# Query-major score pass: the mask for the second query tile moved from a TensorE identity matmul to a masked VectorE reduction

A Trainium2 kernel in raw Bass, reviewed for correctness before it was run.

## The reference

~~~python
import numpy as np
import jax
import jax.numpy as jnp
def _softmax(x, axis=-1):
    return jax.nn.softmax(x, axis=axis)
def _gelu(x):
    return jax.nn.gelu(x, approximate=True)
def _silu(x):
    return jax.nn.silu(x)
def _sigmoid(x):
    return jax.nn.sigmoid(x)
def _layernorm(x, axis=-1, eps=1e-05):
    m = jnp.mean(x, axis=axis, keepdims=True)
    v = jnp.var(x, axis=axis, keepdims=True)
    return (x - m) / jnp.sqrt(v + eps)
def _scatter_add(tgt, idx, src, axis=0):
    return tgt.at[idx].add(src)
def _segment_sum(src, seg, n):
    return jax.ops.segment_sum(src, seg, n)
kernel_name = 'mk_decoder_postln_d1_seqx_r4_727fcc'
def setup_inputs(seed: int=0):
    np.random.seed(seed)
    _w = jnp.asarray
    def _rec_inputs():
        import jax
        import jax.numpy as jnp
        _rk = jax.random.key(seed)
        x = -0.0002928 + 1 * jax.random.normal(jax.random.fold_in(_rk, 1), (8, 256, 256), jnp.float32)
        _lenS = 256 - jax.random.randint(jax.random.fold_in(_rk, 7), (8,), 0, max(1, 256 // 4) + 1, jnp.int32)
        _lenS2 = 256 - jax.random.randint(jax.random.fold_in(_rk, 8), (8,), 0, max(1, 256 // 4) + 1, jnp.int32)
        _ctx_1024P = jax.random.normal(jax.random.fold_in(_rk, 11), (8, 16, 256), jnp.float32)
        _ctx_1024c = jax.random.dirichlet(jax.random.fold_in(_rk, 511), 0.3 * jnp.ones((16,), jnp.float32), (8, 256))
        _ctx_1024t = jnp.einsum('bsk,bkd->bsd', _ctx_1024c, _ctx_1024P)
        _ctx_1024t = _ctx_1024t * jax.lax.rsqrt(jnp.mean(jnp.square(_ctx_1024t)) + 1e-12) * 0.953939
        ctx_1024 = -1.39393e-06 + 0.999914 * (_ctx_1024t + 0.3 * jax.random.normal(jax.random.fold_in(_rk, 611), (8, 256, 256), jnp.float32))
        return (x, ctx_1024)
    x, ctx_1024 = _rec_inputs()
    def _L0_attn_setup():
        import jax, jax.numpy as jnp
        import numpy as np
        B, T, D = (2, 512, 256)
        H, W = (16, 64)
        HD = D // H
        key = jax.random.key(seed)
        ks = jax.random.split(key, 5)
        s = 0.02
        return {'x': jax.random.normal(ks[0], (B, T, D), dtype=jnp.float32), 'Wqkv': jax.random.normal(ks[1], (3 * D, D), dtype=jnp.float32) * s, 'bqkv': jax.random.normal(ks[2], (3 * D,), dtype=jnp.float32) * s, 'Wo': jax.random.normal(ks[3], (D, D), dtype=jnp.float32) * s, 'bo': jax.random.normal(ks[4], (D,), dtype=jnp.float32) * s}
    _L0_attn_all = _L0_attn_setup()
    _L0_attn_in = {k: v for k, v in _L0_attn_all.items() if k in ('Wqkv', 'bqkv', 'Wo', 'bo')}
    del _L0_attn_all
    def _L0_xattn_setup():
        import jax, jax.numpy as jnp
        import numpy as np
        NUM_HEADS = 16
        EMBED = 256
        ATTN = 256
        HEAD_DIM = ATTN // NUM_HEADS
        NEG = -2.0 ** 32 + 1.0
        LN_EPS = 1e-05
        def _layer_norm(x, gamma, beta):
            mu = jnp.mean(x, axis=-1, keepdims=True)
            var = jnp.mean(jnp.square(x - mu), axis=-1, keepdims=True)
            return (x - mu) * jax.lax.rsqrt(var + LN_EPS) * gamma + beta
        key = jax.random.key(seed)
        ks = jax.random.split(key, 12)
        B, S = (2, 512)
        scale_in = 1.0 / np.sqrt(EMBED)
        return {'query': jax.random.normal(ks[0], (B, S, EMBED), jnp.float32), 'key': jax.random.normal(ks[1], (B, S, EMBED), jnp.float32), 'value': jax.random.normal(ks[2], (B, S, EMBED), jnp.float32), 'Wq': jax.random.normal(ks[3], (EMBED, ATTN), jnp.float32) * scale_in, 'bq': jnp.zeros((ATTN,), jnp.float32), 'Wk': jax.random.normal(ks[4], (EMBED, ATTN), jnp.float32) * scale_in, 'bk': jnp.zeros((ATTN,), jnp.float32), 'Wv': jax.random.normal(ks[5], (EMBED, ATTN), jnp.float32) * scale_in, 'bv': jnp.zeros((ATTN,), jnp.float32), 'gamma': jnp.ones((ATTN,), jnp.float32), 'beta': jnp.zeros((ATTN,), jnp.float32)}
    _L0_xattn_all = _L0_xattn_setup()
    _L0_xattn_in = {k: v for k, v in _L0_xattn_all.items() if k in ('Wq', 'bq', 'Wk', 'bk', 'Wv', 'bv', 'gamma', 'beta')}
    del _L0_xattn_all
    def _L0_ffn_setup():
        import jax, jax.numpy as jnp
        import numpy as np
        NUM_GROUPS = 2
        EXPERT_CAPACITY = 160
        NUM_SELECTED = 2
        key = jax.random.key(seed)
        k1, k2, k3, k4 = jax.random.split(key, 4)
        B, S, H, E, F = (4, 512, 256, 8, 1024)
        return {'input_emb': jax.random.normal(k1, (B, S, H), dtype=jnp.float32), 'w_router': jax.random.normal(k2, (H, E), dtype=jnp.float32) * 0.02, 'wi': jax.random.normal(k3, (E, H, F), dtype=jnp.float32) * 0.02, 'wo': jax.random.normal(k4, (E, F, H), dtype=jnp.float32) * 0.02}
    _L0_ffn_all = _L0_ffn_setup()
    _L0_ffn_in = {k: v for k, v in _L0_ffn_all.items() if k in ('w_router', 'wi', 'wo')}
    del _L0_ffn_all
    return {'x': x, 'ctx_1024': ctx_1024, 'L0_attn_Wqkv': _L0_attn_in['Wqkv'], 'L0_attn_bqkv': _L0_attn_in['bqkv'], 'L0_attn_Wo': _L0_attn_in['Wo'], 'L0_attn_bo': _L0_attn_in['bo'], 'L0_xattn_Wq': _L0_xattn_in['Wq'], 'L0_xattn_bq': _L0_xattn_in['bq'], 'L0_xattn_Wk': _L0_xattn_in['Wk'], 'L0_xattn_bk': _L0_xattn_in['bk'], 'L0_xattn_Wv': _L0_xattn_in['Wv'], 'L0_xattn_bv': _L0_xattn_in['bv'], 'L0_xattn_gamma': _L0_xattn_in['gamma'], 'L0_xattn_beta': _L0_xattn_in['beta'], 'L0_ffn_w_router': _L0_ffn_in['w_router'], 'L0_ffn_wi': _L0_ffn_in['wi'], 'L0_ffn_wo': _L0_ffn_in['wo']}
def reference(x, ctx_1024, L0_attn_Wqkv, L0_attn_bqkv, L0_attn_Wo, L0_attn_bo, L0_xattn_Wq, L0_xattn_bq, L0_xattn_Wk, L0_xattn_bk, L0_xattn_Wv, L0_xattn_bv, L0_xattn_gamma, L0_xattn_beta, L0_ffn_w_router, L0_ffn_wi, L0_ffn_wo):
    import jax
    import jax.numpy as jnp
    def _L0_attn_ref(x, Wqkv, bqkv, Wo, bo):
        import jax, jax.numpy as jnp
        import numpy as np
        B, T, D = (2, 512, 256)
        H, W = (16, 64)
        HD = D // H
        b, t, d = x.shape
        qkv = x @ Wqkv.T + bqkv
        qkv = qkv.reshape(b, t, 3, H, HD)
        q = jnp.transpose(qkv[:, :, 0], (0, 2, 1, 3))
        k = jnp.transpose(qkv[:, :, 1], (0, 2, 1, 3))
        v = jnp.transpose(qkv[:, :, 2], (0, 2, 1, 3))
        scores = jnp.einsum('bhid,bhjd->bhij', q, k) / jnp.sqrt(jnp.float32(HD))
        i = jnp.arange(t)[:, None]
        j = jnp.arange(t)[None, :]
        mask = (j <= i) & (j >= i - (W - 1))
        scores = jnp.where(mask, scores, -jnp.inf)
        probs = jax.nn.softmax(scores, axis=-1)
        y = jnp.einsum('bhij,bhjd->bhid', probs, v)
        y = jnp.transpose(y, (0, 2, 1, 3)).reshape(b, t, d)
        return y @ Wo.T + bo
    def _L0_xattn_ref(query, key, value, Wq, bq, Wk, bk, Wv, bv, gamma, beta):
        import jax, jax.numpy as jnp
        import numpy as np
        NUM_HEADS = 16
        EMBED = 256
        ATTN = 256
        HEAD_DIM = ATTN // NUM_HEADS
        NEG = -2.0 ** 32 + 1.0
        LN_EPS = 1e-05
        def _layer_norm(x, gamma, beta):
            mu = jnp.mean(x, axis=-1, keepdims=True)
            var = jnp.mean(jnp.square(x - mu), axis=-1, keepdims=True)
            return (x - mu) * jax.lax.rsqrt(var + LN_EPS) * gamma + beta
        B, S, _ = query.shape
        H, D = (NUM_HEADS, HEAD_DIM)
        q = jax.nn.relu(query @ Wq + bq)
        k = jax.nn.relu(key @ Wk + bk)
        v = jax.nn.relu(value @ Wv + bv)
        qh = q.reshape(B, S, H, D)
        kh = k.reshape(B, S, H, D)
        vh = v.reshape(B, S, H, D)
        scores = jnp.einsum('bqhd,bkhd->bhqk', qh, kh) / jnp.sqrt(jnp.float32(D))
        causal = jnp.tril(jnp.ones((S, S), jnp.bool_))
        scores = jnp.where(causal[None, None], scores, jnp.float32(NEG))
        probs = jax.nn.softmax(scores, axis=-1)
        out = jnp.einsum('bhqk,bkhd->bqhd', probs, vh).reshape(B, S, H * D)
        out = out + q
        return _layer_norm(out, gamma, beta)
    def _L0_ffn_ref(input_emb, w_router, wi, wo):
        import jax, jax.numpy as jnp
        import numpy as np
        NUM_GROUPS = 2
        EXPERT_CAPACITY = 160
        NUM_SELECTED = 2
        B, S, H = input_emb.shape
        E = w_router.shape[1]
        G = NUM_GROUPS
        T = B * S // G
        C = EXPERT_CAPACITY
        K = NUM_SELECTED
        x = input_emb.reshape(G, T, H)
        router_logits = jnp.einsum('gth,he->gte', x.astype(jnp.float32), w_router.astype(jnp.float32))
        router_probs = jax.nn.softmax(router_logits, axis=-1)
        gate, idx = jax.lax.top_k(router_probs, K)
        mask = jax.nn.one_hot(idx, E, dtype=jnp.float32)
        mask_kt = jnp.swapaxes(mask, 1, 2).reshape(G, K * T, E)
        pos = jnp.cumsum(mask_kt, axis=1) * mask_kt - 1.0
        pos = jnp.swapaxes(pos.reshape(G, K, T, E), 1, 2)
        disp_k = jax.nn.one_hot(pos, C, dtype=jnp.float32) * mask[..., None]
        dispatch = disp_k.sum(axis=2)
        combine = jnp.einsum('gtk,gtkec->gtec', gate, disp_k)
        expert_in = jnp.einsum('gtec,gth->egch', dispatch, x)
        h = jax.nn.relu(jnp.einsum('egch,ehf->egcf', expert_in, wi))
        expert_out = jnp.einsum('egcf,efh->egch', h, wo)
        y = jnp.einsum('gtec,egch->gth', combine, expert_out)
        return y.reshape(B, S, H)
    x = _layernorm(x + _L0_attn_ref(x, L0_attn_Wqkv, L0_attn_bqkv, L0_attn_Wo, L0_attn_bo), axis=-1)
    x = _layernorm(x + _L0_xattn_ref(x, ctx_1024, ctx_1024, L0_xattn_Wq, L0_xattn_bq, L0_xattn_Wk, L0_xattn_bk, L0_xattn_Wv, L0_xattn_bv, L0_xattn_gamma, L0_xattn_beta), axis=-1)
    x = _layernorm(x + _L0_ffn_ref(x, L0_ffn_w_router, L0_ffn_wi, L0_ffn_wo), axis=-1)
    return x
_drawn_inputs = setup_inputs
def setup_inputs(seed=0):
    import zlib
    import numpy as np
    out = dict(_drawn_inputs(seed))
    spreads = {'L0_xattn_bq': (0.0, 0.1),
     'L0_xattn_bk': (0.0, 2.0),
     'L0_xattn_bv': (0.0, 0.1),
     'L0_xattn_gamma': (1.0, 0.2),
     'L0_xattn_beta': (0.0, 0.1)}
    factors = {'L0_attn_bqkv': 5.039}
    for name, (base, spread) in spreads.items():
        noise = np.random.default_rng([zlib.crc32(name.encode()), seed]).standard_normal(out[name].shape)
        drawn = base * np.exp(spread * noise) if base else spread * noise
        out[name] = jnp.asarray(drawn.astype(out[name].dtype))
    for name, factor in factors.items():
        out[name] = (out[name] * factor).astype(out[name].dtype)
    return out
~~~

## The kernel before

This version passed the check below.

Parts that the change does not touch are left out, as marked.

~~~python
from contextlib import ExitStack
import concourse.bass as bass
from concourse import mybir
F32 = mybir.dt.float32
BF16 = mybir.dt.bfloat16
U32 = mybir.dt.uint32
ALU = mybir.AluOpType
ACT = mybir.ActivationFunctionType
AX = mybir.AxisListType.X
P = 128
B, T, D = 8, 256, 256
H, HD, WIN = 16, 16, 64
C = D // P
HC = H // C
QT = T // P
NT = B * QT
G = H // 4
Q_SLOTS = (0, 1, 0, 1, 2, 0)
K_SLOTS = (0, 0, 1, 1, 0, 2)
SIDE = len(Q_SLOTS) * 16
KR = 6 * HD
MR = 3
KEYS0 = {"s": 192, "c": 256}
JOBS = 3 * G
E, TOPK, CAP, F = 8, 2, 160, 1024
GROUPS = 2
GB = B // GROUPS
GT = NT // GROUPS
FC = F // P
REST = CAP - P
ZW = 2 * D // 8
NG = E * TOPK * GT
ROW = D + 4
TOKENS = NT * P
NO_TOKEN = 1e9
ID, GATE, ID4 = D, D + 1, D + 2
BAD = 4096.0
NEG = -3.0e38
EPS = 1e-5
UNITS = [("s", 0), ("s", 1), ("s", 2), ("s", 3), ("c", 0), ("s", 4), ("c", 1), ("s", 5), ("c", 2), ("s", 6), ("c", 3), ("s", 7),
         ("c", 4), ("c", 5), ("c", 6), ("c", 7)]
UNIT_OF = {u: k for k, u in enumerate(UNITS)}
PAIRS = 4
TOK = 3
X1S = 4
WSLOTS = 4
XES = 5
X_SLOT = (0, 1, 2, 3, 0, 1, 2, 0)
X_TURN = (1, 1, 1, 1, 2, 2, 2, 3)
X_BEFORE = {4: 0, 5: 1, 6: 2, 7: 4}
LOADS = ((-20, 0), (-17.3, 1), (-16, 2), (-5, 3), (-4, 4), (2, 5), (6, 6), (14, 7), (22, 8), (26, 9))
PASSES = [(e, 0) for e in range(E)] + [(e, 1) for e in reversed(range(E))]
def first_slot(k):
    return JOBS * k + (2 if k >= 4 else 0)
def in_order():
# ... lines 56 to 58 left out
    for k, (layer, b) in enumerate(UNITS):
# ... lines 60 to 69 left out
        else:
# ... lines 71 to 73 left out
            for at, name in ((-19, "KC"), (-18, "CK"), (late - 11.5, "XC"), (late - 10.2, "QC"), (late - 9.2, "SC"), (late - 6, "XA"), (10, "VC"),
                             (33.3, "FQ"), (34.4, "R1"), (35.2, "L1"), (37, "R2"), (37.7, "L2")):
                add(n0 + at, name, k)
            for at, name in ((38.4, "XS"), (38.5, "XR"), (40, "RT")) if b == B - 1 else ((39.4, "XS"), (39.5, "XR"), (40.9, "RT")):
                add(n0 + at, name, k)
        for j in range(JOBS):
            add(n0 + j, "N", k, j)
# ... lines 81 to 86 left out
        add(n0 + 32.9, "YB", k)
    for at, i in LOADS:
        add(at, "LD", i)
    for n in range(GROUPS):
        end = first_slot(UNIT_OF[("c", (n + 1) * GB - 1)]) + 41
        for at, name in ((0, "GA"), (1, "GP"), (2, "GC"), (3, "GD")):
            add(end + at, name, n)
        for i in range(TOPK * GT):
            add(end + 3.1 + 0.75 * i, "GS", n, i)
# ... lines 96 to 112 left out
    for c in range(GB):
        add(begin[E] + 4.2 + 0.1 * c, "FL", 0, c)
        for at, name in ((2.6, "FM"), (2.8, "FR"), (4.5, "FF"), (4.6, "FN"), (4.9, "FS")):
            add(begin[E + 1 + c] + at, name, 0, c)
        add(begin[-1] + 1.6 + 0.01 * c, "FL", 1, c)
        for at, name in ((0, "FM"), (0.1, "FR"), (1.3, "FF"), (1.4, "FN"), (1.5, "FS")):
            add(begin[-1] + 2 + c + at, name, 1, c)
    return [seg[2:] for seg in sorted(plan)]
PLAN = in_order()
WORK_SEGS = ("QS", "KS", "VS", "KC", "XC", "QC", "VC", "FQ", "XR", "RT", "MT", "YA", "YB", "Y2", "WO", "GP", "XT", "H0", "H1", "H2", "EY")
WB = 3
WORK_TURN = {seg[0:2]: (i % WB, i // WB) for i, seg in enumerate(seg for seg in PLAN if seg[0] in WORK_SEGS)}
def weights_of(i):
    e = i if i < E else 2 * WSLOTS + 3 - i
    return e, e % WSLOTS
def weight_turn(e, n):
    return 1 if e < WSLOTS and n == 0 else 2 if e >= WSLOTS else 3
def attention_and_experts(nc: bass.Bass, a, out):
    with ExitStack() as ctx:
        def sb(name, shape, dt=F32):
            return ctx.enter_context(nc.sbuf_tensor(name, shape, dt))
        def sem(name):
            return ctx.enter_context(nc.semaphore(name))
        def sems(name, n):
            return [sem(f"{name}{i}") for i in range(n)]
        work = [ctx.enter_context(nc.psum_tensor(f"work{i}", [P, 512], F32)) for i in range(WB)]
        nat = [ctx.enter_context(nc.psum_tensor(f"nat{i}", [P, 512], F32)) for i in range(2)]
        byk = [ctx.enter_context(nc.psum_tensor(f"byk{i}", [P, 512], F32)) for i in range(2)]
        pv = ctx.enter_context(nc.psum_tensor("pv", [P, 512], F32))
        ident = sb("ident", [P, P])
        identb = sb("identb", [P, P], BF16)
        causal_q = sb("causal_q", [P, 1, P], BF16)
        window_q = sb("window_q", [P, 1, P], BF16)
        window_q1 = sb("window_q1", [P, 1, 192], BF16)
        causal_k = sb("causal_k", [P, 1, P], BF16)
        window_k0 = sb("window_k0", [P, 1, 192], BF16)
        window_k1 = sb("window_k1", [P, 1, P], BF16)
        mq0 = {"s": window_q, "c": causal_q}
        mq1 = {"s": window_q1, "c": causal_q}
        mk0 = {"s": window_k0, "c": causal_k}
        mk1 = {"s": window_k1, "c": causal_k}
        ws = sb("ws", [P, C, 3 * D])
        woT = sb("woT", [P, C, D])
        wc = {n: sb(f"w{n}_c", [P, C, D]) for n in "qkv"}
        bias = sb("bias", [P, 4 * C])
        rows = sb("rows", [P, 5, D])
        bv = {"s": rows[:, 0, :], "c": rows[:, 1, :]}
        bo, gamma, beta = (rows[:, i, :] for i in (2, 3, 4))
        wr = sb("wr", [P, C, 8])
        xres = sb("xres", [P, NT, ROW])
        xT = sb("xT", [P, TOK, C, T])
        cT = sb("cT", [P, TOK, C, T])
        fq = sb("fq", [P, X1S, C, T])
        fk = sb("fk", [P, C, T])
        resq = sb("resq", [P, C, T])
        res_sk = sb("res_sk", [P, C, T])
        resk = sb("resk", [P, C, T])
        parts = {k: sb(f"parts_{k}", [P, 2, 3, C, T], BF16) for k in "qk"}
        PAIR_U = H * T
        arena = sb("arena", [P, PAIRS * PAIR_U])
        stack = {}
        for i in range(PAIRS):
            for n, side in enumerate("qk"):
                at = i * PAIR_U + n * PAIR_U // 2
                stack[side, i] = arena[:, at:at + PAIR_U // 2].bitcast(BF16).rearrange("p (h t) -> p h t", h=H)
        vone = {layer: sb(f"v_{layer}", [P, 2, QT, H, 32]) for layer in "sc"}
        negm = sb("negm", [P, 2, QT, H])
        rm = sb("rm", [P, QT, H])
        mp = sb("mp", [P, 2, QT, P], BF16)
# ... lines 182 to 218 left out
        def flat(tile, names):
            return tile[tuple([slice(None)] * len(tile.shape))].rearrange(f"p {names} -> p ({names})")
        no_rows = flat(fq, "s c t")[:, X1S * C * T - 4 * ROW:]
        wi, wo = [], []
        for i in range(WSLOTS):
            at = i * PAIR_U
            wi.append(arena[:, at:at + C * F].rearrange("p (c n) -> p c n", c=C))
            wo.append(arena[:, at + C * F:at + PAIR_U].rearrange("p (c n) -> p c n", c=FC))
        hT = [flat(xT, "s c t")[:, 0:FC * CAP].rearrange("p (f t) -> p f t", f=FC), flat(ws, "c n")[:, 0:FC * CAP].rearrange("p (f t) -> p f t", f=FC)]
        xe = [flat(vone["s"], "s t h d")[:, i * 2 * ROW:(i + 1) * 2 * ROW].rearrange("p (t d) -> p t d", t=2) for i in range(3)]
# ... lines 229 to 235 left out
        x_dram = nc.dram_tensor("expert_x", [E * GROUPS * CAP, ROW], F32).ap()
        y_dram = nc.dram_tensor("token_y", [TOKENS + P + P // 4, D], F32).ap()
# ... lines 238 to 289 left out
        def _(sp):
# ... lines 291 to 311 left out
            def side_k(k, n, layer, b):
                stack_side("k", k)
                if k < PAIRS:
                    if k == 0:
                        sp.wait_ge(pool_cols, 1)
                    sp.dma_start(stack["k", k][KR:KR + MR, :, :].rearrange("p h t -> p (h t)").rearrange("p (a b) -> p a b", b=P),
                                 onesb[0:MR, :].unsqueeze(1).broadcast_to([MR, H * T // P, P])).then_inc(ones_in[k], 16)
            def MT(k, n, layer, b):
                emptied(sp, "MT", k)
# ... lines 321 to 323 left out
            def EL(x, _, layer, b):
# ... lines 325 to 338 left out
                sp.dma_start(xe[x % XES][:, 0, :], x_dram[row:row + P, :]).then_inc(xe_in[x % XES], 16)
                sp.dma_start(xe[x % XES][:, 1, :], x_dram[row + P:row + CAP, :].unsqueeze(0).broadcast_to([P // REST, REST, ROW]))\
                    .then_inc(xe_in[x % XES], 16)
            out_v = out.rearrange("b (t p) d -> p (b t) d", p=P)
# ... lines 343 to 357 left out
            sp.wait_ge(out_stored, 16 * B)
        @block.tensor
        def _(pe):
            def work_job(name, k, emit):
# ... lines 362 to 364 left out
            def transposes(bank, srcs):
                for i, src in enumerate(srcs):
                    last = nc.tensor.transpose(bank[:, i * P:(i + 1) * P], src, ident[:, :])
                return last
            def by_feature(bank, w, m0, tokens):
                for m in range(C):
                    for c in range(C):
                        last = nc.tensor.matmul(bank[:, m * T:(m + 1) * T], w[:, c, m0 + m * P:m0 + (m + 1) * P], tokens[:, c, :],
                                                start=(c == 0), stop=(c == C - 1))
                return last
            def by_token(bank, w, n0, tokens):
                for t in range(QT):
                    for c in range(C):
                        last = nc.tensor.matmul(bank[:, t * D:(t + 1) * D], tokens[:, c, t * P:(t + 1) * P], w[:, c, n0:n0 + D],
                                                start=(c == 0), stop=(c == C - 1))
                return last
            def QS(k, n, layer, b):
                if b == 0:
                    pe.wait_ge(ws_in, 16)
                pe.wait_ge(x_in[X_SLOT[b]], 16 * X_TURN[b])
                work_job("QS", k, lambda bank: by_feature(bank, ws, 0, x_T(b)))
            def KS(k, n, layer, b):
                work_job("KS", k, lambda bank: by_feature(bank, ws, D, x_T(b)))
            def VS(k, n, layer, b):
                if b == 0:
                    pe.wait_ge(w_s_v_in, 16)
                work_job("VS", k, lambda bank: by_token(bank, ws, 2 * D, x_T(b)))
            def KC(k, n, layer, b):
                if b == 0:
                    pe.wait_ge(wc_in["k"], 16)
                pe.wait_ge(c_in[b % TOK], 16 * (b // TOK + 1))
                work_job("KC", k, lambda bank: by_feature(bank, wc["k"], 0, cT[:, b % TOK, :, :]))
            def VC(k, n, layer, b):
                if b == 0:
                    pe.wait_ge(wc_in["v"], 16)
                work_job("VC", k, lambda bank: by_token(bank, wc["v"], 0, cT[:, b % TOK, :, :]))
            def XC(k, n, layer, b):
                pe.wait_ge(x1_ready, b + 1)
                work_job("XC", k, lambda bank: transposes(
                    bank, [x1[:, b % X1S, t, c * P:(c + 1) * P] for c in range(C) for t in range(QT)]))
            def QC(k, n, layer, b):
                if b == 0:
                    pe.wait_ge(wc_in["q"], 16)
                emptied(pe, "XC", k)
                work_job("QC", k, lambda bank: by_feature(bank, wc["q"], 0, x1_T))
            def bank_scores(bank, mask, heads, w, at, emit_pair):
                mw = mask.shape[2]
                nc.tensor.matmul(bank[:, 0:heads * w].rearrange("p (h t) -> p h t", t=w)[:, :, at:at + mw], identb[:, :],
                                 mask[:, :, :].broadcast_to([P, heads, mw]), start=True, stop=False, skip_group_check=True)
                for i in range(heads):
                    lhsT, rhs = emit_pair(i)
                    last = nc.tensor.matmul(bank[:, i * w:(i + 1) * w], lhsT, rhs, start=False, stop=(i == heads - 1), skip_group_check=True)
                return last
            def N(k, j, layer, b):
                q, ks = stack["q", k % PAIRS], stack["k", k % PAIRS]
                if j == 0:
                    if k == 0:
                        pe.wait_ge(masks_ready, 1)
                    pe.wait_ge(stacked["q"][k % PAIRS], SIDE * (k // PAIRS + 1))
                    pe.wait_ge(stacked["k"][k % PAIRS], SIDE * (k // PAIRS + 1))
                job = JOBS * k + j
                wait(pe, nat_free[job % 2], job // 2)
                g, i = divmod(j, 3)
                bank = nat[job % 2]
                if i == 0:
                    h0 = 4 * g
                    last = bank_scores(bank, mq0[layer], 4, P, 0, lambda h: (q[0:KR, h0 + h, 0:P], ks[0:KR, h0 + h, 0:P]))
                else:
                    h0, w = 4 * g + 2 * (i - 1), KEYS0[layer]
                    last = bank_scores(bank, mq1[layer], 2, w, w - mq1[layer].shape[2],
                                       lambda h: (q[0:KR, h0 + h, P:T], ks[0:KR, h0 + h, T - w:T]))
                last.then_inc(nat_full[job % 2], 1)
            def MT(k, n, layer, b):
                pe.wait_ge(mp_ready, k + 1)
                def emit(bank):
                    o = bank[:, :].bitcast(BF16)
                    for t in range(QT):
                        last = nc.tensor.transpose(o[:, t * P:(t + 1) * P], mp[:, k % 2, t, :], identb[:, :])
                    return last
                work_job("MT", k, emit)
            def T_(k, j, layer, b):
                q, ks = stack["q", k % PAIRS], stack["k", k % PAIRS]
                if j == 0:
                    pe.wait_ge(m_rows[k % 2], 16 * MR * (k // 2 + 1))
                    if k < PAIRS:
                        pe.wait_ge(ones_in[k], 16)
                job = JOBS * k + j
                wait(pe, exp_ready, job - 1)
                g, i = divmod(j, 3)
                bank = byk[job % 2]
                if i < 2:
                    h0, w = 4 * g + 2 * i, KEYS0[layer]
                    last = bank_scores(bank, mk0[layer], 2, w, 0, lambda h: (ks[0:KR + MR, h0 + h, 0:P], q[0:KR + MR, h0 + h, 0:w]))
                else:
                    h0 = 4 * g
                    last = bank_scores(bank, mk1[layer], 4, P, 0, lambda h: (ks[0:KR + MR, h0 + h, P:T], q[0:KR + MR, h0 + h, P:T]))
                last.then_inc(byk_full[job % 2], 1)
            def PV(k, g, layer, b):
                pe.wait_ge(exp_ready, JOBS * k + 3 * g + 3)
# ... lines 464 to 471 left out
                for kt in range(QT):
                    for j in range(4):
                        cols, src = ((0, KEYS0[layer]), (0, KEYS0[layer])) if kt == 0 else ((P, T), (256, 384))
                        last = nc.tensor.matmul(pv[32 * j:32 * j + 32, o + cols[0]:o + cols[1]], vone[layer][:, b % 2, kt, 4 * g + j, :],
                                                probs[:, g % 2, j, src[0]:src[1]], start=(kt == 0), stop=(kt == QT - 1),
                                                skip_group_check=True)
                last.then_inc(pv_full, 1)
            def Y1(name, t):
                def handle(k, n, layer, b):
# ... lines 481 to 499 left out
            def RT(k, n, layer, b):
# ... lines 501 to 503 left out
                def emit(bank):
                    for t in range(QT):
                        for c in range(C):
                            last = nc.tensor.matmul(bank[:, t * 8:(t + 1) * 8], x2_T[:, c, t * P:(t + 1) * P], wr[:, c, :],
                                                    start=(c == 0), stop=(c == C - 1))
                    return last
                work_job("RT", k, emit)
            def GP(n, _, layer, b):
# ... lines 512 to 560 left out
        def _(act):
            nc.scalar.preload_act_table_set("natural_log_exp_and_others")
            def two(bank):
                return bank[:, :].rearrange("p (a b) -> p a b", a=2)
            def biased(dst, name, k, first, func):
                bank = computed(act, name, k)
                for m in range(C):
# ... lines 568 to 588 left out
            def KC(k, n, layer, b):
# ... lines 590 to 593 left out
                biased(fk[:, :, :], "KC", k, 3 * C, ACT.Relu).then_inc(released("KC", k), 1)
            def copy_out(name, dst, prior=None):
                def handle(k, n, layer, b):
                    bank = computed(act, name, k)
                    if prior is not None and b > 0:
                        computed(act, prior, UNIT_OF[layer, b - 1])
                    nc.scalar.activation(dst[:, :, :], two(bank), ACT.Copy).then_inc(released(name, k), 1)
                return handle
            def MT(k, n, layer, b):
# ... lines 603 to 605 left out
            def T_(k, j, layer, b):
# ... lines 607 to 609 left out
                if i == 0:
                    wait(act, pv_full, G * k + g - 1)
                act.wait_ge(byk_full[job % 2], job // 2 + 1)
                bank = byk[job % 2]
                if i < 2:
                    dst, src = probs[:, g % 2, 2 * i:2 * i + 2, 0:n0], bank[:, 0:2 * n0].rearrange("p (a b) -> p a b", a=2)
                else:
                    dst, src = probs[:, g % 2, :, 256:384], bank[:, :].rearrange("p (a b) -> p a b", a=4)
                nc.scalar.activation(dst, src, ACT.Exp, scale=0.25).then_inc(exp_ready, 1)
            def PV(k, g, layer, b):
                if g % 2 == 0:
# ... lines 621 to 626 left out
            def rstd_of(norm, number, y, variance, log):
# ... lines 628 to 631 left out
                act.wait_ge(lnv_ready[norm], number + 1)
                nc.scalar.activation(y, log, ACT.Exp, scale=-0.5).then_inc(rstd_ready[norm], 1)
            def R1(k, n, layer, b):
                rstd_of("c", 2 * b, rstd["c"][:, :], mv["c"][:, :, 1], lnv["c"][:, :])
# ... lines 636 to 674 left out
            def clear(k, n, layer, b):
                if b == 0:
                    act.wait_ge(zeros_ready, 1)
                    nc.scalar.dma_start(x_dram.rearrange("(p n a) d -> p n (a d)", p=P, a=4),
                                        no_rows.unsqueeze(1).broadcast_to([P, E * GROUPS * CAP // P // 4, 4 * ROW])).then_inc(cleared, 16)
            def XT(x, _, layer, b):
                bank = computed(act, "XT", x)
# ... lines 682 to 698 left out
            def FN(n, c, layer, _):
                b = n * GB + c
                act.wait_ge(shift_ready, b + 1)
                for t in range(b * QT, (b + 1) * QT):
                    last = nc.scalar.activation(xres[:, t, 0:D], xres[:, t, 0:D], ACT.Identity, bias=last_shift[:, t:t + 1],
                                                scale=last_rstd[:, t:t + 1])
                last.then_inc(out_ready, 1)
            walk({"QS": QS, "KS": KS, "KC": KC, "QC": QC, "XC": copy_out("XC", x1_T), "Y2": copy_out("Y2", yn_T, "WO"),
                  "XR": copy_out("XR", x2_T, "RT"), "MT": MT, "T": T_, "PV": PV, "R1": R1, "R2": R2, "R3": R3, "GC": GC, "XB": clear, "LD": LD, "WL": WL,
                  "XT": XT, "H0": hidden("H0", range(0, 3)), "H2": hidden("H2", range(6, 8)), "FR": FR, "FN": FN})
        @block.vector
        def _(dve):
            V = nc.vector
# ... lines 712 to 739 left out
            def SC(k, n, layer, b):
                dve.wait_ge(part0["q"], k + 1)
                emptied(dve, "QC", k)
                wait(dve, split["q"], k)
                p = [parts["q"][:, k % 2, i, :, :] for i in range(3)]
                link(V.tensor_tensor(resq[:, :, :], fq[:, b % X1S, :, :], p[0], ALU.subtract))
                link(V.tensor_copy(p[1], resq[:, :, :]))
                V.tensor_tensor(p[2], resq[:, :, :], p[1], ALU.subtract).then_inc(split["q"], 1)
            def v_out(name, k, layer, b):
                if b == 0:
                    dve.wait_ge(rows_in, 16)
                if b >= 2:
                    dve.wait_ge(pv_full, G * UNIT_OF[layer, b - 2] + G)
                bank = computed(dve, name, k)
                return V.tensor_tensor(vone[layer][:, b % 2, :, :, 0:HD], bank[:, :].rearrange("p (t h d) -> p t h d", t=QT, h=H),
                                       bv[layer].unsqueeze(1).broadcast_to([P, QT, D]).rearrange("p t (h d) -> p t h d", h=H), ALU.add)
            def VS(k, n, layer, b):
                v_out("VS", k, layer, b).then_inc(released("VS", k), 1)
            def VC(k, n, layer, b):
                v_out("VC", k, layer, b).then_inc(released("VC", k), 1)
            def N(k, j, layer, b):
                job = JOBS * k + j
                g, i = divmod(j, 3)
                bank = nat[job % 2]
                dve.wait_ge(nat_full[job % 2], job // 2 + 1)
                if i == 0:
                    dst, src = negm[:, k % 2, 0, 4 * g:4 * g + 4], bank[:, :].rearrange("p (h k) -> p h k", h=4)
                else:
                    w = KEYS0[layer]
                    dst = negm[:, k % 2, 1, 4 * g + 2 * i - 2:4 * g + 2 * i]
                    src = bank[:, 0:2 * w].rearrange("p (h k) -> p h k", h=2)
                V.tensor_reduce(dst, src, AX, ALU.max, negate=True).then_inc(nat_free[job % 2], 1)
            def MP(k, n, layer, b):
                for i in range(2):
                    dve.wait_ge(nat_free[i], JOBS // 2 * (k + 1))
                if k >= 2:
                    computed(dve, "MT", k - 2)
                m, p = negm[:, k % 2, :, :], [mp[:, k % 2, :, i * H:(i + 1) * H] for i in range(3)]
                link(V.tensor_copy(p[0], m))
                link(V.tensor_tensor(rm[:, :, :], m, p[0], ALU.subtract))
                link(V.tensor_copy(p[1], rm[:, :, :]))
                V.tensor_tensor(p[2], rm[:, :, :], p[1], ALU.subtract).then_inc(mp_ready, 1)
            def moments(layer):
                for t in range(QT):
                    i = V.bn_stats(stats[layer][:, t, :], r[layer][:, t, :])
                link(i)
                for t in range(QT):
                    i = V.bn_aggr(mv[layer][:, t, :], stats[layer][:, t, :])
                i.then_inc(var_ready[layer], 1)
            def newton_step(y, variance, tmp):
                link(V.tensor_tensor(tmp, y, y, ALU.mult))
                link(V.scalar_tensor_tensor(out=tmp, in0=variance, scalar=EPS, in1=tmp, op0=ALU.add, op1=ALU.mult))
                link(V.tensor_scalar(tmp, tmp, -0.5, 1.5, ALU.mult, ALU.add))
                link(V.tensor_tensor(y, y, tmp, ALU.mult))
            def refine(layer, number):
                dve.wait_ge(rstd_ready[layer], number + 1)
                newton_step(rstd[layer][:, :], mv[layer][:, :, 1], newton[:, :])
            def Y1(name, t):
                def handle(k, n, layer, b):
                    bank = computed(dve, name, k)
                    if layer == "s" and b > 0:
                        computed(dve, "Y2", UNIT_OF["s", b - 1])
                    y = bank[:, :].rearrange("p (h d) -> p h d", h=H)
                    link(V.reciprocal(rec[:, t, :], y[:, :, HD]))
                    i = V.tensor_tensor(ynat[layer][:, t, :].rearrange("p (h d) -> p h d", h=H), y[:, :, 0:HD],
                                        rec[:, t, :].unsqueeze(2).broadcast_to([P, H, HD]), ALU.mult)
                    i.then_inc(released(name, k), 1)
                    if layer == "s" and t == QT - 1:
                        emptied(dve, "YA", k)
                        emptied(dve, "YB", k)
# ... lines 810 to 881 left out
            def GC(n, _, layer, b):
# ... lines 883 to 889 left out
                link(V.tensor_tensor(before[:, :], before[:, :], choice[:, n, :], ALU.mult))
                link(V.tensor_reduce(pos[:, n, :], before[:, :].rearrange("p (e kt) -> p kt e", e=E), AX, ALU.add))
                V.tensor_scalar(late[:, n, :], pos[:, n, :], float(CAP), BAD, ALU.is_gt, ALU.mult)
                link(V.tensor_tensor(slot[:, n, :], slot[:, n, :], pos[:, n, :], ALU.add))
                link(V.tensor_tensor(slot[:, n, :], slot[:, n, :], late[:, n, :], ALU.add))
                V.tensor_copy(put[:, n * TOPK * GT:(n + 1) * TOPK * GT], slot[:, n, :]).then_inc(routed, 1)
            def GD(n, _, layer, b):
                tiles = slice(n * GT, (n + 1) * GT)
                dve.wait_ge(expd_ready, n + 1)
                link(V.tensor_reduce(esum[:, tiles], expd[:, tiles, :], AX, ALU.add))
                link(V.reciprocal(esum[:, tiles], esum[:, tiles]))
                V.tensor_tensor(gates[:, tiles, :], expd[:, tiles, 0:TOPK], esum[:, tiles].unsqueeze(2).broadcast_to([P, GT, TOPK]), ALU.mult)\
                    .then_inc(gates_ready, 1)
            def H1(x, _, layer, b):
                bank = computed(dve, "H1", x)
                if x >= 2:
                    computed(dve, "EY", x - 2)
                V.tensor_scalar(hT[x % 2][:, 3:6, :], bank[:, 0:3 * CAP].rearrange("p (f t) -> p f t", f=3), 0.0, None, ALU.max)\
                    .then_inc(released("H1", x), 1)
            def EY(x, _, layer, b):
# ... lines 910 to 913 left out
                if x == 0:
                    dve.wait_ge(pool_cols, 1)
                V.tensor_scalar(target[:, x % 2, 0:1], x_e[:, 0, ID:ID + 1], spare[:, 0:1], None, ALU.min)
                V.tensor_scalar(target[:, x % 2, 1:2], x_e[:, 1, ID4:ID4 + 1], quarter[:, :], spare[:, 1:2], ALU.add, ALU.min).then_inc(targets, 1)
                V.tensor_scalar(ye[x % 2][:, 1, 0:ZW], bank[:, D:D + ZW], x_e[:, 1, GATE:GATE + 1], None, ALU.mult)
                V.tensor_scalar(ye[x % 2][:, 0, :], bank[:, 0:D], x_e[:, 0, GATE:GATE + 1], None, ALU.mult).then_inc(released("EY", x), 1)
            def FM(n, c, layer, _):
                b = n * GB + c
# ... lines 922 to 925 left out
                link(i)
                for t in tiles:
                    i = V.bn_aggr(last_mv[:, t, :], last_stats[:, t, :])
                i.then_inc(var_ready["out"], 1)
            def FF(n, c, layer, _):
                b = n * GB + c
                dve.wait_ge(rstd_ready["out"], b + 1)
                tiles = slice(b * QT, (b + 1) * QT)
                newton_step(last_rstd[:, tiles], last_mv[:, tiles, 1], last_newton[:, tiles])
                V.scalar_tensor_tensor(out=last_shift[:, tiles], in0=last_mv[:, tiles, 0], scalar=-1.0, in1=last_rstd[:, tiles],
                                       op0=ALU.mult, op1=ALU.mult).then_inc(shift_ready, 1)
            walk({"LD": LD, "SQ": SQ, "SK": SK, "SC": SC, "VS": VS, "VC": VC, "N": N, "MP": MP, "YA": Y1("YA", 0), "YB": Y1("YB", 1),
                  "FQ": FQ, "L1": L1, "L2": L2, "WO": WO, "L3": L3, "RT": RT, "GA": GA, "GC": GC, "GD": GD,
                  "H1": H1, "EY": EY, "FM": FM, "FF": FF})
        @block.gpsimd
        def _(pool):
            g_ = nc.gpsimd
            seq = [0]
            def link(ins):
                seq[0] += 1
                ins.then_inc(pool_seq, 1)
                pool.wait_ge(pool_seq, seq[0])
            def keep(m, base, cm, step):
                return g_.affine_select(out=m[:, :, :], in_=m[:, :, :], compare_op=ALU.is_ge, fill=NEG, base=base,
                                        pattern=[[0, 1], [step, m.shape[2]]], channel_multiplier=cm)
            g_.memset(ident[:, :], 0.0)
            g_.memset(identb[:, :], 0.0)
            for m in (causal_q, window_q, window_q1, causal_k, window_k0, window_k1):
                last = g_.memset(m[:, :, :], 0.0)
            link(last)
            g_.affine_select(out=identb[:, :], in_=identb[:, :], compare_op=ALU.not_equal, fill=1.0, base=0,
                             pattern=[[-1, P]], channel_multiplier=1)
            g_.affine_select(out=ident[:, :], in_=ident[:, :], compare_op=ALU.not_equal, fill=1.0, base=0,
                             pattern=[[-1, P]], channel_multiplier=1).then_inc(ident_ready, 1)
            keep(causal_q, 0, 1, -1)
            keep(window_q, 0, 1, -1)
            keep(window_q1, P - WIN, 1, -1)
            keep(causal_k, 0, -1, 1)
            keep(window_k0, 0, -1, 1)
            link(keep(window_k1, 0, -1, 1))
            keep(window_q, WIN - 1, -1, 1)
            keep(window_q1, -1, -1, 1)
            keep(window_k0, WIN - 1, 1, -1)
            keep(window_k1, WIN - 1, 1, -1).then_inc(masks_ready, 1)
            g_.memset(no_rows, NO_TOKEN).then_inc(zeros_ready, 1)
            for j in range(P // REST):
                link(g_.memset(quarter[j * REST:(j + 1) * REST, :], float(j)))
            link(g_.iota(spare[:, 0:1], [[0, 1]], base=TOKENS, channel_multiplier=1, allow_small_or_imprecise_dtypes=True))
            link(g_.iota(spare[:, 1:2], [[0, 1]], base=4 * (TOKENS + P), channel_multiplier=1, allow_small_or_imprecise_dtypes=True))
            g_.memset(onesb[:, :], 1.0).then_inc(pool_cols, 1)
            g_.memset(tri[:, :], 1.0)
            g_.memset(goes_on[:, :], 1.0)
            for n in range(GROUPS):
                g_.memset(gbase[:, n, :], float(n * CAP - 1))
            link(g_.iota(iota_e[:, :], [[1, E]], base=0, channel_multiplier=0, allow_small_or_imprecise_dtypes=True))
            link(g_.memset(goes_on[:, :].rearrange("p (a b) -> p a b", b=TOPK * GT)[:, :, 0:1], 0.0))
            g_.affine_select(out=tri[:, :], in_=tri[:, :], compare_op=ALU.is_ge, fill=0.0, base=0,
                             pattern=[[1, P]], channel_multiplier=-1).then_inc(pool_consts, 1)
            link(g_.memset(xres[:, :, D:ROW], 0.0))
            g_.iota(xres[:, :, ID:ID + 1], [[P, NT], [0, 1]], base=0, channel_multiplier=1, allow_small_or_imprecise_dtypes=True)
            g_.iota(xres[:, :, ID4:ID4 + 1], [[4 * P, NT], [0, 1]], base=0, channel_multiplier=4, allow_small_or_imprecise_dtypes=True)\
                .then_inc(numbered, 1)
            def put_gates(tile, tiles, k):
                g_.tensor_copy(xres[:, tile:tile + tiles, GATE], gates[:, tile:tile + tiles, k]).then_inc(ids_ready, 1)
            def CK(k, n, layer, b):
# ... lines 991 to 997 left out
            def XB(k, n, layer, b):
# ... lines 999 to 1002 left out
                x_b = xres[:, b * QT:(b + 1) * QT, 0:D]
                g_.tensor_tensor(x_b, x_b, bo.unsqueeze(1).broadcast_to([P, QT, D]), ALU.add).then_inc(xb_ready, 1)
            def XA(k, n, layer, b):
                pool.wait_ge(x1_ready, b + 1)
                computed(pool, "XC", k)
                x1_b = x1[:, b % X1S, :, :]
                g_.tensor_tensor(x1_b, x1_b, beta.unsqueeze(1).broadcast_to([P, QT, D]), ALU.add).then_inc(x1b_ready, 1)
            def VC(k, n, layer, b):
                emptied(pool, "VC", k)
                v = vone["c"][:, b % 2, :, :, 0:HD]
                g_.tensor_scalar(v, v, 0.0, None, ALU.max).then_inc(v_ready, 1)
            def GS(n, i, layer, b):
                k, j = divmod(i, GT)
                half = j // (GT // 2)
                tile = n * GT + j
                if i == 0:
# ... lines 1019 to 1025 left out
                    pool.wait_ge(ids_ready, 3 * n + 1)
                if k == 1 and j % (GT // 2) == 0:
                    pool.wait_ge(put_done[0][half], GT // 2 * 16 * (n + 1))
                    put_gates(tile, GT // 2, 1)
                    pool.wait_ge(ids_ready, 3 * n + half + 2)
                col = n * (TOPK * GT) + i
                pool.indirect_dma_start(out=x_dram, out_offset=bass.IndirectOffsetOnAxis(ap=put[:, col:col + 1], axis=0),
                                        in_=xres[:, tile, :], in_offset=None, bounds_check=E * GROUPS * CAP - 1, oob_is_err=False)\
                    .then_inc(put_done[k][half], 16)
            def ES(x, _, layer, b):
# ... lines 1036 to 1041 left out
                pool.indirect_dma_start(out=y_dram, out_offset=bass.IndirectOffsetOnAxis(ap=target[:, x % 2, 0:1], axis=0),
                                        in_=ye[x % 2][:, 0, :], in_offset=None, compute_op=ALU.add).then_inc(y_stored[x % 2], 16)
                pool.indirect_dma_start(out=y_dram.rearrange("n (j d) -> (n j) d", j=4),
                                        out_offset=bass.IndirectOffsetOnAxis(ap=target[:, x % 2, 1:2], axis=0),
                                        in_=ye[x % 2][:, 1, 0:ZW], in_offset=None, compute_op=ALU.add).then_inc(y_stored[x % 2], 16)
            walk({"CK": CK, "XB": XB, "XA": XA, "VC": VC, "GS": GS, "ES": ES})
def by_partition(a):
# ... lines 1049 to 1075 left out
def kernel(**inputs):
# ... lines 1077 to 1081 left out
    for name, array in laid_out({name: np.asarray(array) for name, array in inputs.items()}).items():
        arrays[f"in_{name}"] = np.ascontiguousarray(array)
        a[name] = nc.dram_tensor(f"in_{name}", array.shape, mybir.dt.from_np(array.dtype), kind="ExternalInput").ap()
    out = nc.dram_tensor("out", [B, T, D], F32, kind="ExternalOutput").ap()
# ... lines 1086 to 1089 left out
~~~

## The change

For the second query tile of each head, the version drops the identity matmul that preloads the mask into the score bank, which takes work off TensorE. VectorE now adds a bf16 mask while it reads the scores from PSUM. One `tensor_tensor_reduce` per head negates the sum and takes the minimum, which yields minus the masked row maximum directly in `negm`. A full-width causal mask, `causal_q1`, is built for the cross layer, and the elementwise result goes to a small throwaway tile, `after_mask`.

~~~diff
--- before.py
+++ after.py
@@ -147,9 +147,11 @@
         causal_k = sb("causal_k", [P, 1, P], BF16)
         window_k0 = sb("window_k0", [P, 1, 192], BF16)
         window_k1 = sb("window_k1", [P, 1, P], BF16)
         mq0 = {"s": window_q, "c": causal_q}
-        mq1 = {"s": window_q1, "c": causal_q}
+        causal_q1 = sb("causal_q1", [P, 1, 256], BF16)
+        after_mask = sb("after_mask", [P, 256], BF16)
+        mq1 = {"s": window_q1, "c": causal_q1}
         mk0 = {"s": window_k0, "c": causal_k}
         mk1 = {"s": window_k1, "c": causal_k}
         ws = sb("ws", [P, C, 3 * D])
         woT = sb("woT", [P, C, D])
@@ -407,14 +409,16 @@
                     pe.wait_ge(wc_in["q"], 16)
                 emptied(pe, "XC", k)
                 work_job("QC", k, lambda bank: by_feature(bank, wc["q"], 0, x1_T))
             def bank_scores(bank, mask, heads, w, at, emit_pair):
-                mw = mask.shape[2]
-                nc.tensor.matmul(bank[:, 0:heads * w].rearrange("p (h t) -> p h t", t=w)[:, :, at:at + mw], identb[:, :],
-                                 mask[:, :, :].broadcast_to([P, heads, mw]), start=True, stop=False, skip_group_check=True)
+                if mask is not None:
+                    mw = mask.shape[2]
+                    nc.tensor.matmul(bank[:, 0:heads * w].rearrange("p (h t) -> p h t", t=w)[:, :, at:at + mw], identb[:, :],
+                                     mask[:, :, :].broadcast_to([P, heads, mw]), start=True, stop=False, skip_group_check=True)
                 for i in range(heads):
                     lhsT, rhs = emit_pair(i)
-                    last = nc.tensor.matmul(bank[:, i * w:(i + 1) * w], lhsT, rhs, start=False, stop=(i == heads - 1), skip_group_check=True)
+                    last = nc.tensor.matmul(bank[:, i * w:(i + 1) * w], lhsT, rhs, start=(mask is None and i == 0), stop=(i == heads - 1),
+                                            skip_group_check=True)
                 return last
             def N(k, j, layer, b):
                 q, ks = stack["q", k % PAIRS], stack["k", k % PAIRS]
                 if j == 0:
@@ -430,9 +434,9 @@
                     h0 = 4 * g
                     last = bank_scores(bank, mq0[layer], 4, P, 0, lambda h: (q[0:KR, h0 + h, 0:P], ks[0:KR, h0 + h, 0:P]))
                 else:
                     h0, w = 4 * g + 2 * (i - 1), KEYS0[layer]
-                    last = bank_scores(bank, mq1[layer], 2, w, w - mq1[layer].shape[2],
+                    last = bank_scores(bank, None, 2, w, 0,
                                        lambda h: (q[0:KR, h0 + h, P:T], ks[0:KR, h0 + h, T - w:T]))
                 last.then_inc(nat_full[job % 2], 1)
             def MT(k, n, layer, b):
                 pe.wait_ge(mp_ready, k + 1)
@@ -763,13 +767,18 @@
                 bank = nat[job % 2]
                 dve.wait_ge(nat_full[job % 2], job // 2 + 1)
                 if i == 0:
                     dst, src = negm[:, k % 2, 0, 4 * g:4 * g + 4], bank[:, :].rearrange("p (h k) -> p h k", h=4)
+                    V.tensor_reduce(dst, src, AX, ALU.max, negate=True).then_inc(nat_free[job % 2], 1)
                 else:
                     w = KEYS0[layer]
-                    dst = negm[:, k % 2, 1, 4 * g + 2 * i - 2:4 * g + 2 * i]
-                    src = bank[:, 0:2 * w].rearrange("p (h k) -> p h k", h=2)
-                V.tensor_reduce(dst, src, AX, ALU.max, negate=True).then_inc(nat_free[job % 2], 1)
+                    if job == 1:
+                        dve.wait_ge(masks_ready, 1)
+                    for h in range(2):
+                        head = 4 * g + 2 * i - 2 + h
+                        last = V.tensor_tensor_reduce(out=after_mask[:, 0:w], in0=bank[:, h * w:(h + 1) * w], in1=mq1[layer][:, 0, :], scale=-1.0,
+                                                      scalar=-NEG, op0=ALU.add, op1=ALU.min, accum_out=negm[:, k % 2, 1, head:head + 1])
+                    last.then_inc(nat_free[job % 2], 1)
             def MP(k, n, layer, b):
                 for i in range(2):
                     dve.wait_ge(nat_free[i], JOBS // 2 * (k + 1))
                 if k >= 2:
@@ -949,9 +958,9 @@
                 return g_.affine_select(out=m[:, :, :], in_=m[:, :, :], compare_op=ALU.is_ge, fill=NEG, base=base,
                                         pattern=[[0, 1], [step, m.shape[2]]], channel_multiplier=cm)
             g_.memset(ident[:, :], 0.0)
             g_.memset(identb[:, :], 0.0)
-            for m in (causal_q, window_q, window_q1, causal_k, window_k0, window_k1):
+            for m in (causal_q, window_q, window_q1, causal_q1, causal_k, window_k0, window_k1):
                 last = g_.memset(m[:, :, :], 0.0)
             link(last)
             g_.affine_select(out=identb[:, :], in_=identb[:, :], compare_op=ALU.not_equal, fill=1.0, base=0,
                              pattern=[[-1, P]], channel_multiplier=1)
@@ -959,8 +968,9 @@
                              pattern=[[-1, P]], channel_multiplier=1).then_inc(ident_ready, 1)
             keep(causal_q, 0, 1, -1)
             keep(window_q, 0, 1, -1)
             keep(window_q1, P - WIN, 1, -1)
+            keep(causal_q1, P, 1, -1)
             keep(causal_k, 0, -1, 1)
             keep(window_k0, 0, -1, 1)
             link(keep(window_k1, 0, -1, 1))
             keep(window_q, WIN - 1, -1, 1)
~~~

## The check

The check is the build for the chip, then a run in the instruction-level simulator with its race detector on. The run must end, and the outputs must be finite and agree with the reference within bounds. The ways it can end:

A. it passes
B. a data race: two accesses to the same memory (SBUF, PSUM or DRAM) that nothing orders, a PSUM bank conflict among them
C. a semaphore race: a wait that different increments can meet, or an increment or clear that is not ordered with a wait and can change what the wait sees
D. deadlock or hang: instructions wait on each other for ever, whether the build finds the cycle, the simulator stops, or the run times out
E. NaN or inf turns up in an output or on the way
F. wrong values: finite, but they differ from the reference by more than the check allows
G. a read of memory that was never written or still holds another tile's data, or an access out of bounds
H. the build refuses the kernel: no space, an operand or instruction that the hardware rules do not allow, or a check of the builder such as low-precision accumulation
I. the chip stops the program with an error

## The review, before the run

**PSUM without the mask matmul.** With `mask=None`, head 0 issues `start=True` on columns 0:w and head 1 issues `start=False` on w:2w. The PSUM page says a first matmul clears the written-bits of the whole bank in the quadrants it writes. Head 1 therefore overwrites stale columns. The old cross-layer path relied on the same rule, since its mask covered only 128:256 and 384:512. Two heads of 192 or 256 fp32 columns fit one bank. Safe.

**Mask geometry.** `keep(causal_q1, P, 1, -1)` keeps 128 + p - j >= 0, so key j <= 128 + p, which is correct for query row 128 + p. `window_q1` keeps p+1 <= j <= p+64 over keys starting at 64. That is 64 keys ending at the query. `mq1[layer]` is exactly `w` wide in both layers. Safe.

**Mask readiness.** `causal_q1` is cleared before `link(last)` and selected before the later `link(keep(window_k1...))`. The final `keep` raises `masks_ready`. VectorE waits at `job == 1`, its first use of any mask, and the masks are never rewritten. Safe.

**Numerics.** The result is min(3e38, -(s + mask)). Masked lanes give about 3e38, which is finite in fp32 and in bf16. Every row has an unmasked key, so `negm` is minus the true maximum. Rounding of the throwaway bf16 output would matter little, because the softmax is normalised by its own sum. This assumes `scale` applies to the sum before the reduction.

**Semaphores.** Only the second head increments `nat_free`, so there is still one increment per job and six per bank per unit. `JOBS // 2 * (k + 1)` in `MP` and `job // 2` on TensorE still match. Completion of head 1 covers head 0, as `moments` already assumes by linking only its last `bn_stats`. No new circular wait appears.

**Operands.** One input is in PSUM and one in SBUF, both starting at partition 0. `accum_out` is fp32. Legal as far as the rules shown go.

**Space.** The two new tiles add 1 KiB per partition. The visible allocations come to about 163,000 bytes. The hidden ones (`probs`, `x1`, `ynat`, `r`, the transposed copies) plausibly bring the total near 205,000 of about 213,000 usable. It probably fits, but the margin cannot be confirmed.

**`after_mask`, the least trusted place.** Both heads of a job write `out=after_mask[:, 0:w]`, with the same address and the same w. Nothing stands between them. The first call has neither `link` nor `then_inc`. The second call increments `nat_free`, but VectorE does not wait on it before the next write. That wait comes only in `MP`.

There are 8 jobs with i > 0 per unit, so 16 writes to the same bytes per unit, over 16 units. The wait on `nat_full[job % 2]` does not help between the two heads. Between jobs it may also fail, because the banks alternate and TensorE may have filled the other bank before the last reduction completed.

On the engine, ordered writes of a value nobody reads are harmless. The detector judges ordering, not use. The VectorE page says the drain between operations is not a data-visibility fence.

The existing code orders same-engine conflicts that are not read-after-write. `SC` waits on VectorE's own `split["q"]` before it overwrites `resq`. GpSimd links the `xres[:, :, D:ROW]` memset before the `iota` that overwrites part of it. No visible line leaves two VectorE writes to the same bytes without an intervening wait, so nothing shows that this pattern is accepted. If the detector counts in-order writes of one engine as ordered, the version passes.

Chances: A 36%, B 44%, C 1%, D 1%, E 2%, F 4%, G 1%, H 10%, I 1%.

Forecast: B

## The result

The version failed with a data race.

~~~text
RaceCondition: Single-core race (core 0)
WRITE(after_mask) without proper synchronization with prior op WRITE(after_mask) which is DVE instruction #22, but this WRITE is only synchronized with DVE instructions through #19.
Prior Instruction I-6037 : DVE TENSOR_TENSOR_REDUCE_ADD_MIN wait:S[masks_ready]>=1 out=[dt.bfloat16@after_mask_set:[[256, 128], [1, 192]], dt.float32@negm_set+16:[[64, 128], [1, 1]]] in=[dt.float32@nat1_set:[[512, 128], [1, 192]], dt.bfloat16@window_q1_set:[[192, 128], [1, 192]], 300000000000000000000000000000000000000, -1] isa_opcode=174 verify=True op_name=TENSOR_TENSOR_REDUCE_ADD_MIN rd1_en=True subdim=0 shape=CustomDveShape.TTSS imm2=0.0 row=1 perf_max=0 stateful=False 
Current Instruction I-6038 : DVE TENSOR_TENSOR_REDUCE_ADD_MIN out=[dt.bfloat16@after_mask_set:[[256, 128], [1, 192]], dt.float32@negm_set+17:[[64, 128], [1, 1]]] in=[dt.float32@nat1_set+192:[[512, 128], [1, 192]], dt.bfloat16@window_q1_set:[[192, 128], [1, 192]], 300000000000000000000000000000000000000, -1] isa_opcode=174 verify=True op_name=TENSOR_TENSOR_REDUCE_ADD_MIN rd1_en=True subdim=0 shape=CustomDveShape.TTSS imm2=0.0 row=1 perf_max=0 stateful=False 
~~~

## The repair

A later version passed the same check. Against the failing version:

~~~diff
--- before.py
+++ after.py
@@ -143,19 +143,19 @@
         identb = sb("identb", [P, P], BF16)
         causal_q = sb("causal_q", [P, 1, P], BF16)
         window_q = sb("window_q", [P, 1, P], BF16)
         window_q1 = sb("window_q1", [P, 1, 192], BF16)
         causal_k = sb("causal_k", [P, 1, P], BF16)
         window_k0 = sb("window_k0", [P, 1, 192], BF16)
         window_k1 = sb("window_k1", [P, 1, P], BF16)
         mq0 = {"s": window_q, "c": causal_q}
         causal_q1 = sb("causal_q1", [P, 1, 256], BF16)
-        after_mask = sb("after_mask", [P, 256], BF16)
+        after_mask = sb("after_mask", [P, 2, 2, 256], BF16)
         mq1 = {"s": window_q1, "c": causal_q1}
         mk0 = {"s": window_k0, "c": causal_k}
         mk1 = {"s": window_k1, "c": causal_k}
         ws = sb("ws", [P, C, 3 * D])
         woT = sb("woT", [P, C, D])
         wc = {n: sb(f"w{n}_c", [P, C, D]) for n in "qkv"}
         bias = sb("bias", [P, 4 * C])
         rows = sb("rows", [P, 5, D])
         bv = {"s": rows[:, 0, :], "c": rows[:, 1, :]}
@@ -769,19 +769,19 @@
                 if i == 0:
                     dst, src = negm[:, k % 2, 0, 4 * g:4 * g + 4], bank[:, :].rearrange("p (h k) -> p h k", h=4)
                     V.tensor_reduce(dst, src, AX, ALU.max, negate=True).then_inc(nat_free[job % 2], 1)
                 else:
                     w = KEYS0[layer]
                     if job == 1:
                         dve.wait_ge(masks_ready, 1)
                     for h in range(2):
                         head = 4 * g + 2 * i - 2 + h
-                        last = V.tensor_tensor_reduce(out=after_mask[:, 0:w], in0=bank[:, h * w:(h + 1) * w], in1=mq1[layer][:, 0, :], scale=-1.0,
+                        last = V.tensor_tensor_reduce(out=after_mask[:, job % 2, h, 0:w], in0=bank[:, h * w:(h + 1) * w], in1=mq1[layer][:, 0, :], scale=-1.0,
                                                       scalar=-NEG, op0=ALU.add, op1=ALU.min, accum_out=negm[:, k % 2, 1, head:head + 1])
                     last.then_inc(nat_free[job % 2], 1)
             def MP(k, n, layer, b):
                 for i in range(2):
                     dve.wait_ge(nat_free[i], JOBS // 2 * (k + 1))
                 if k >= 2:
                     computed(dve, "MT", k - 2)
                 m, p = negm[:, k % 2, :, :], [mp[:, k % 2, :, i * H:(i + 1) * H] for i in range(3)]
                 link(V.tensor_copy(p[0], m))
~~~

## Which parts matter

Each of these was run through the same check:

- only the part of the repair at lines 152 to 152 (from `after_mask = sb("after_mask", [P, 256], BF16)`) of the failing version: was refused by the build ("IndexError: slice (Some(0), Some(192), None) for dimension 1 is out of range [0, 2] for [128, 2, 2, 256] /   line 713, in attention_and_experts: @block.vector /   line 946, in _: walk({"LD": LD, "SQ": SQ, "SK": SK, "SC": SC, "VS": VS, "VC": VC, "N": N, "MP": MP, "YA": Y1("YA", 0), "YB": Y1("YB", 1),")
- only the part of the repair at lines 778 to 778 (from `last = V.tensor_tensor_reduce(out=after_mask[:, 0:w], in0=bank[:, h * `) of the failing version: was refused by the build ("IndexError: too many indices for AP: access pattern is 2-dimensional, but 4 were indexed /   line 713, in attention_and_experts: @block.vector /   line 946, in _: walk({"LD": LD, "SQ": SQ, "SK": SK, "SC": SC, "VS": VS, "VC": VC, "N": N, "MP": MP, "YA": Y1("YA", 0), "YB": Y1("YB", 1),")

## Why

The fault is the destination `out=after_mask[:, 0:w]` inside `for h in range(2):`. Both heads of a job write the same bytes of one tile, and no wait lies between the two instructions. Only the second carries `last.then_inc(nat_free[job % 2], 1)`. The first increments nothing, and the next line VectorE runs is the second write.

The message can be placed exactly. The prior instruction carries `wait:S[masks_ready]>=1`, which VectorE's `N` issues only at `job == 1`. With `job = JOBS * k + j` that is k = 0, j = 1, hence g = 0 and i = 1. It reads `nat1` from column 0 and writes `negm_set+16`. `negm` is `[P, 2, QT, H]` with H = 16, so this is slot 0, tile 1, head 0. The current instruction reads `nat1_set+192` and writes `negm_set+17`, which is head 1. The two `negm` outputs differ, but the `after_mask_set` pattern is identical, 192 columns from the start.

The first write is VectorE instruction #22. At the second, VectorE had waited only on work that covers its instructions through #19. The detector therefore treats two VectorE writes to the same bytes as unordered unless a wait or an explicit drain covers the first. The stop comes at the first pair of masked reductions.

The repair makes the tile `[P, 2, 2, 256]` and writes `after_mask[:, job % 2, h, 0:w]`. The `h` index removes the reported conflict, because the two heads of a job no longer share bytes.

The `job % 2` index deals with neighbouring jobs. Job 2 waits on `nat_full[0]`. TensorE raised that after `wait(pe, nat_free[0], 1)`, which says that job 0 is done and says nothing of job 1. With separate halves, a half is reused only by a job of the same parity, and for that reuse an order exists. Head 1 of the earlier job raises `nat_free[job % 2]`, TensorE waits for it with `wait(pe, nat_free[job % 2], job // 2)`, and `nat_full[job % 2]` then releases VectorE.

The chain also holds across units. Job 13 needs `nat_free[1]` at 6, which jobs 1, 3, 5, 7, 9 and 11 supply, so job 11 has finished with its half.

The repair therefore separates the bytes that nothing ordered and leaves only reuse that existing waits order; it does not merely hide the report. It adds no semaphore and no wait.

The runs of parts show only that shape and index must change together. The new shape alone and the new index alone were each refused by the build with an IndexError. They do not separate the two added dimensions. A tile indexed by `h` alone was not run. By the waits visible in `N`, it would leave jobs 1 and 2 unordered, unless another segment's wait falls between them in the plan, part of which is left out.

The mask geometry, the PSUM start flags, the `masks_ready` wait and the `nat_free` counts are unchanged by the repair. The repaired version passes with them, so they had no part in the failure.

## On a chip

Probably only the checker objects: both writes come from one engine whose queue the Trainium skill's PSUM page calls strict FIFO, and no line of the code reads `after_mask`, so its final content cannot reach an output. The skill's VectorE page measures stale data for a same-engine read after write, not for two writes, and no chip run is shown.

## The review in hindsight

The review forecast B and named the right tile. The deciding step was "Both heads of a job write `out=after_mask[:, 0:w]`, with the same address and the same w. Nothing stands between them." It then noted that the first call has "neither `link` nor `then_inc`", and it kept apart two questions: whether the value matters and whether the writes are ordered ("The detector judges ordering, not use").

It left open whether in-order writes of one engine count as ordered, and so kept 36% on A. The kernel's own habit of waiting on VectorE's own semaphore, as in `SC`, was the best evidence available, and the review used it.

Its remark that neighbouring jobs may also conflict, because the banks alternate, fits the `job % 2` dimension of the repair, though no run isolates that part. The doubt about space is closed: the repaired version needs 1,536 bytes more per partition than the failing one and still built. No real flaw stands out.

## What to carry to other kernels

A throwaway output is still a write. When one reduction becomes several calls that each need a scratch destination, check every pair of calls that share it for a wait between them, even on one engine. The race detector does not take issue order within VectorE as ordering. Giving scratch one slot per call and per bank parity lets the semaphores that already guard the banks order the reuse, provided their chain is counted through to the job that last used the slot.
